# A change to a kernel

A Trainium2 kernel in raw Bass. Each change is traced through the code before it is run; then its result is given, and at the end why.

## The kernel

This version passes the check below. Parts that the changes do not touch are left out, as marked.

~~~python
from contextlib import ExitStack
import concourse.bass as bass
from concourse import mybir
F32 = mybir.dt.float32
F32R = mybir.dt.float32r
I32 = mybir.dt.int32
I16 = mybir.dt.int16
ALU = mybir.AluOpType
ACT = mybir.ActivationFunctionType
AX_X = mybir.AxisListType.X
P = 128
EPS = 1e-5
# ... lines 13 to 17 left out
    def times(self, a, b=0):
        c = a * self.k + b
        return c if self.i is None else self.i * (a * self.step) + c
# ... lines 21 to 23 left out
    def mod(self, n):
        assert self.step % n == 0
        return self.k % n
def wait(eng, sem, value):
    if not isinstance(value, int) or value > 0:
        eng.wait_ge(sem, value)
def gnn_moe_kernel(nc, x, src, dst, etype, basis, att, gate_w, root, bias,
                   moe_gate_wT, moe_gate_b, w1T, sb1, rb1, w2T, sb2, rb2, out):
    N, H = x.shape
    E = src.shape[0]
    KC = H // P
    QT = 4
    NB = basis[0].shape[0]
    R = att[0].shape[0]
    NE = rb1.shape[0]
    FH = w1T.shape[1]
    FC = FH // P
# ... lines 41 to 44 left out
    PW = 2 * P
# ... lines 46 to 49 left out
    ISUB = 120 // NB
# ... lines 51 to 70 left out
    w_dram = [nc.dram_tensor(f"w_dram{l}", (R * ISUB, P, H), F32, kind="Internal").ap() for l in range(2)]
    ctx = ExitStack()
    with ctx:
        base = nc.sbuf_base + (-nc.sbuf_base) % 64
        top = [base]
        def place(name, shape, dt=F32, at=None):
            size = 2 if dt == I16 else 4
            for n in shape[1:]:
                size *= n
            if at is None:
                at = top[0]
                top[0] = at + size + (-size) % 32
            return nc.alloc_sbuf_tensor_at(name, shape, dt, offset=at), at + size + (-size) % 32
        def sb(name, shape, dt=F32):
            return place(name, shape, dt)[0]
        ident = sb("ident", [P, P])
        ones_lower = sb("ones_lower", [P, PW])
        ones, lower = ones_lower[:, 0:P], ones_lower[:, P:PW]
        before = sb("before", [P, P])
# ... lines 90 to 103 left out
        mv = sb("mv", [P, 4, 2, 2])
        rstd = sb("rstd", [P, 4, 2])
        nmr = sb("nmr", [P, 4, 2])
        ebn = sb("ebn", [P, 4, 6])
        emv = sb("emv", [P, 4, 2])
        erstd = sb("erstd", [P, 4, 1])
        enmr = sb("enmr", [P, 4, 1])
        logit = sb("logit", [P, 4])
        gate = sb("gate", [P, 4])
        e_type = sb("e_type", [ER, EC], I32)
        e_src = sb("e_src", [ER, EC], I32)
        e_dst = sb("e_dst", [ER, EC], I32)
        e_rec = sb("e_rec", [ER, EC, 2], I32)
        e_zero = sb("e_zero", [ER, EC])
        e_scan = sb("e_scan", [ER, EC])
        e_f = sb("e_f", [ER, 4, EC])
        e_i = sb("e_i", [ER, 4, EC], I32)
        e_pos = sb("e_pos", [ER, EC], I32)
        e_iota = sb("e_iota", [ER, EC])
        n_col = sb("n_col", [P, 4], I32)
        minus_half = sb("minus_half", [P, 4])
        n_colf = sb("n_colf", [P, 4])
        t_iota = sb("t_iota", [P, NPAIR + 1])
        fill_rec = sb("fill_rec", [P, ET, 2], I32)
        zeros = sb("zeros", [P, H])
        gw = sb("gw", [P, KC, NE])
# ... lines 130 to 136 stand in the diff
        lo_row = sb("lo_row", [P, 1])
        common = top[0]
        w1h, e1 = place("w1h", [P, KC, FH], F32R, at=common)
        w1l, e2 = place("w1l", [P, KC, FH], F32R, at=e1)
        w2l, e3 = place("w2l", [P, FC, H], F32R, at=e2)
        w2h, e4 = place("w2h", [P, FC, H], F32R, at=e3)
        stage_w1, _ = place("stage_w1", [P, KC, FH], at=e1)
        stage_w2, _ = place("stage_w2", [P, FC, H], at=e2)
        root1h, a1 = place("root1h", [P, KC, H], F32R, at=common)
        root1l, a2 = place("root1l", [P, KC, H], F32R, at=a1)
        basis_t, a3 = place("basis_t", [BP, 2, 4, H], at=a2)
        wevac, a4 = place("wevac", [P, 2, 2, H], at=a3)
        th_b, a5 = place("th_b", [P, 2, H], F32R, at=a3)
        tl_b, a6 = place("tl_b", [P, 2, H], F32R, at=a5)
        assert a6 <= a4 and e3 <= a3 <= e4
        late = max(e4, a4)
        top[0] = late
        root2h, root2l = sb("root2h", [P, KC, H], F32R), sb("root2l", [P, KC, H], F32R)
        root2_end = top[0]
        wrh, wrl = sb("wrh", [P, R * ISUB, H], F32R), sb("wrl", [P, R * ISUB, H], F32R)
        m_at = top[0]
        row_src = sb("row_src", [P, ET * P], I16)
        stage0, s1 = place("stage0", [P, KC, H], at=m_at)
        assert s1 <= top[0]
        late_out, _ = place("late_out", [P, 2, H], at=m_at)
        xy_at = top[0]
        xin = sb("xin", [P, 4, 2, H])
        yout_at = top[0]
        yout = sb("yout", [P, 2, 2, H])
        xn_at = top[0]
        xn_a = sb("xn_a", [P, 2, H])
        th_a, tl_a = sb("th", [P, 2, H], F32R), sb("tl", [P, 2, H], F32R)
        xe_at = top[0]
        gx = sb("gx", [P, 6, H])
        xn_e = sb("xn_e", [P, 4, H])
        eh_at = top[0]
        eh, el = sb("eh", [P, 2, H], F32R), sb("el", [P, 2, H], F32R)
        same_at = top[0]
        same = sb("same", [P, 2, 2, PW], F32R)
        msg = sb("msg", [P, 4, H])
        stage1, s2 = place("stage1", [P, KC, H], at=xe_at)
        assert s2 <= top[0]
        scratch_at = top[0]
        scratch = sb("scratch", [P, H])
        assert top[0] <= nc.sbuf_usable_end, (top[0], nc.sbuf_usable_end)
        th, tl = (th_a, th_b), (tl_a, tl_b)
        xr, f1 = place("xr", [P, 2, QT, H], at=xe_at)
        cwt, f2 = place("cwt", [P, 2, QT * P], F32R, at=f1)
        tn, f3 = place("tn", [P, QT, H], at=eh_at)
        zr, f4 = place("zr", [P, 4, QT, H], at=root2_end)
        tth, f5 = place("tth", [P, 2, KC, QT * P], F32R, at=late)
        ttl, f6 = place("ttl", [P, 2, KC, QT * P], F32R, at=xy_at)
        gel, f7 = place("gel", [P, 2, QT * P], at=yout_at)
        gsc, f8 = place("gsc", [P, 2, QT * P], at=f7)
        gth, f9 = place("gth", [P, FC, QT * P], F32R, at=m_at)
        gtl, f10 = place("gtl", [P, FC, QT * P], F32R, at=xn_at)
        lgt, f11 = place("lgt", [P, QT * P], at=f10)
        assert f2 <= eh_at and f3 <= same_at and f4 <= m_at and f5 <= root2_end
        assert f6 <= yout_at and f8 <= xn_at and f9 <= xy_at and f11 <= xe_at
        top[0] = same_at
        gwp = sb("gwp", [P, KC, P], F32R)
        lgs = sb("lgs", [P, QT, NE])
        qbn = sb("qbn", [P, 2, QT, 6])
        qmv = sb("qmv", [P, 2, QT, 2])
        qrstd = sb("qrstd", [P, 2, QT])
        qnmr = sb("qnmr", [P, 2, QT])
        lg = sb("lg", [P, QT, NE])
        lg2 = sb("lg2", [P, QT, NE])
        mx = sb("mx", [P, QT])
        ex = sb("ex", [P, QT, NE])
        sm = sb("sm", [P, QT])
        rc = sb("rc", [P, QT])
        pr = sb("pr", [P, QT, NE])
        mx8 = sb("mx8", [P, QT, 8])
        topv = sb("topv", [P, QT, 8])
# ... lines 212 to 222 stand in the diff
        s_small = sem("small_loaded")
        s_root = [sem("root1_loaded"), sem("root2_loaded")]
        s_pool = sem("pool_consts")
        s_const = sem("consts_made")
        s_apart = [sem("vector_waited"), sem("gpsimd_waited")]
        s_zero_rows = sem("trash_rows_zeroed")
        s_chain = sem("vector_chain")
        s_rooth = sem("root_hi")
        s_rootl = sem("root_lo")
        s_cnt = sem("relation_counted")
        s_pos = sem("positions_known")
        s_fill = sem("records_filled")
        s_rec = sem("record_scattered")
        s_recl = sem("records_loaded")
        s_slots = sem("slots_unpacked")
        s_turned = sem("src_slots_turned")
        s_row16 = sem("src_rows_evacuated")
        s_srow = sem("src_rows_stored")
        s_srcb = sem("src_rows_broadcast")
        s_same = sem("same_known")
        s_sidx = sem("scatter_rows_known")
        s_xin = [sem(f"tile_pair_loaded{i}") for i in range(4)]
        s_stat = sem("stats_known")
        s_norm = sem("tile_normalised")
        s_tp = sem("transposed")
        s_hi = sem("hi_written")
# ... lines 249 to 285 left out
        s_sm2 = sem("moe_small_loaded")
        s_qs = sem("moe_small_made")
# ... lines 288 to 297 left out
        s_bc = sem("weight_spread")
        s_gs = sem("weighted")
# ... lines 300 to 308 left out
        s_ct = sem("weights_ready")
        s_dn = sem("down_done")
        s_oe = sem("out_written")
# ... lines 312 to 406 left out
        def tiles_of(q):
            return QLAST if q.i is None and q.k == NQ - 1 else QT
# ... lines 409 to 412 left out
        def _(sp):
# ... lines 414 to 418 left out
            def load_basis(layer, c):
                rows = basis[layer].rearrange("b (s i) o -> (b s) i o", s=ISUB)
                sl = slice(4 * c.k, 4 * c.k + 4) if c.i is None else bass.ds(c.times(4), 4)
                cg = c + CS * layer
                for q in (slice(0, BMAIN), slice(BMAIN, BP)):
                    sp.dma_start(basis_t[q, cg.mod(2), :, :], rows[q, sl, :]).then_inc(s_bin[cg.mod(2)], 16)
            def store_w(layer, u):
                ug = u + CS // 2 * layer
                wait(sp, s_wv, ug.times(2, 2))
                rows = w_dram[layer].rearrange("m (u c j) o -> u j m c o", c=2, j=4)
                for j in range(4):
                    if u.i is None:
                        dst_rows = rows[u.k, j]
                    else:
                        dst_rows = rows[bass.ds(u.times(1), 1), j].rearrange("u m c o -> m (u c) o")
                    sp.dma_start(dst_rows, wevac[32 * j:32 * j + R * ISUB, ug.mod(2), :, :]).then_inc(s_wst[ug.mod(2)], 16)
            def step(st):
# ... lines 436 to 464 left out
                if st.t.i is None and st.t.k - chunk_end(st.layer) in (-3, 1):
# ... lines 466 to 470 left out
                    rows = slice(4 * first, 4 * last)
                    sp.dma_start(wrl[rows, :, :].bitcast(F32),
                                 w_dram[st.layer].rearrange("m i o -> i m o")[rows]).then_inc(s_wl, 16)
# ... lines 474 to 481 left out
            def zero_late_rows(layer):
                for table, r in zero_rows[layer]:
                    n = min(P, N + PW - r)
                    sp.dma_start(table[r:r + n, :], zeros[0:n, :]).then_inc(s_zero_rows, 16)
# ... lines 486 to 490 left out
                sp.dma_start(stage_w2[:], w2T.rearrange("(c p) d -> p c d", p=P)).then_inc(s_stw, 16)
            for t, a in ((e_type, etype), (e_src, src), (e_dst, dst)):
                sp.dma_start(t[:], a.rearrange("(p c) -> p c", p=ER)).then_inc(s_edges, 16)
            load_pair(SA, Pos(0))
            sp.dma_start(stage0[:], root[0].rearrange("(k p) o -> p k o", p=P)).then_inc(s_root[0], 16)
            for l in range(2):
                sp.dma_start(bias_b[l][:], bias[l].rearrange("(a d) -> a d", a=1).to_broadcast([P, H])).then_inc(s_small, 16)
                for s in range(R):
                    sp.dma_start(gatew[l][:, s, :], gate_w[l][s].rearrange("d a -> a d").to_broadcast([P, H])).then_inc(s_small, 16)
            for g in range(1, 4):
                load_pair(SA, Pos(g))
            for c in range(2):
                load_basis(0, Pos(c))
            sp.dma_start(stage1[:], root[1].rearrange("(k p) o -> p k o", p=P)).then_inc(s_root[1], 16)
            sp.wait_ge(s_const, 1)
            sp.dma_start(records.rearrange("(p t) c -> p t c", p=P), fill_rec[:]).then_inc(s_fill, 16)
            zero_late_rows(0)
            sp.dma_start(gw[:], moe_gate_wT.rearrange("(k p) e -> p k e", p=P)).then_inc(s_sm2, 16)
            sp.dma_start(gbias[:], moe_gate_b.rearrange("(a e) -> a e", a=1).to_broadcast([P, NE])).then_inc(s_sm2, 16)
            sp.dma_start(b1[:, 0:1], sb1.rearrange("n (f a) -> (n f) a", a=1)).then_inc(s_sm2, 16)
            for c in range(1, FC):
                sp.dma_start(b1[:, c:c + 1], rb1[2 * c - 2:2 * c, :].rearrange("e (f a) -> (e f) a", a=1)).then_inc(s_sm2, 16)
            for i in range(3):
                sp.dma_start(b2[i * NR2:i * NR2 + NE, :], rb2).then_inc(s_sm2, 16)
                sp.dma_start(b2[i * NR2 + NE:(i + 1) * NR2, :], sb2).then_inc(s_sm2, 16)
            walk(sp, SA, step)
            flush_stores(SA)
# ... lines 518 to 523 stand in the diff
            def q_rows(table, q):
                if q.i is None and q.k == NQ - 1:
                    return table[N - QLAST * P:N, :].rearrange("(p j) d -> p j d", j=QLAST)
                groups = table[0:QT * P * (NQ - 1), :].rearrange("(q p j) d -> q p j d", p=P, j=QT)
                if q.i is None:
                    return groups[q.k]
                return groups[bass.ds(q.times(1), 1)].rearrange("q p j d -> p (q j) d")
            def q_tiles(q):
                return QLAST if q.i is None and q.k == NQ - 1 else QT
            def load_group(q):
                if q.i is None and q.k >= NQ:
                    return
                load_z(q)
                load_x(q)
            def load_z(q):
                n = q_tiles(q)
                wait(sp, s_ost[q.mod(4)], q.div(4).times(16))
                sp.dma_start(zr[:, q.mod(4), 0:n, :], q_rows(z, q)).then_inc(s_zin[q.mod(4)], 16)
            def load_x(q):
                n = q_tiles(q)
                wait(sp, s_zx, q.times(1, -1))
                sp.dma_start(xr[:, q.mod(2), 0:n, :], q_rows(x, q)).then_inc(s_xr[q.mod(2)], 16)
            def store_group(q):
                n = q_tiles(q)
                wait(sp, s_oe, q.times(QT, n))
                if n != QT:
# ... lines 550 to 572 left out
        def _(pool):
            pool.memset(ident[:], 0.0).then_inc(s_pool, 1)
            pool.memset(ones[:], 1.0).then_inc(s_pool, 1)
            pool.memset(zeros[:], 0.0).then_inc(s_pool, 1)
# ... lines 577 to 583 left out
            pool.memset(lo_row[:], 1.0).then_inc(s_pool, 1)
            pool.memset(minus_half[:], -0.5)
            pool.memset(b2lo[:], 0.0).then_inc(s_pool, 1)
            pool.memset(b2[:], 0.0).then_inc(s_pool, 1)
            pool.wait_ge(s_pool, 10)
            pool.affine_select(out=ident[:], in_=ident[:], compare_op=ALU.not_equal, fill=1.0, base=0,
# ... lines 590 to 596 left out
            pool.affine_select(out=lo_row[:], in_=lo_row[:], compare_op=ALU.is_ge, fill=0.0, base=-NR2,
                               pattern=[[0, 1]], channel_multiplier=1).then_inc(s_pool, 1)
            pool.wait_ge(s_pool, 15)
            pool.affine_select(out=lo_row[:], in_=lo_row[:], compare_op=ALU.is_ge, fill=0.0, base=2 * NR2 - 1,
                               pattern=[[0, 1]], channel_multiplier=-1).then_inc(s_pool, 1)
            picks = b2lo[:, :].rearrange("p (e f) -> p e f", f=64)
            pool.affine_select(out=picks, in_=picks, compare_op=ALU.not_equal, fill=1.0, base=0,
                               pattern=[[-1, NE], [0, 64]], channel_multiplier=1).then_inc(s_pool, 1)
            pool.wait_ge(s_pool, 17)
            pool.affine_select(out=picks, in_=picks, compare_op=ALU.not_equal, fill=1.0, base=-2 * NR2,
                               pattern=[[-1, NE], [0, 64]], channel_multiplier=1).then_inc(s_pool, 1)
            pool.wait_ge(s_pool, 18)
            pool.tensor_copy(sel[:], picks).then_inc(s_pool, 1)
            pool.wait_ge(s_pool, 19)
            pool.sem_inc(s_const, 1)
            for l in range(2):
                for r in range(R):
                    pool.dma_start(att_c[:, l, r:r + 1],
                                   att[l][r].rearrange("(b a) -> b a", a=1).to_broadcast([NB, ISUB])
                                   .rearrange("b (s a) -> b s a", a=1)).then_inc(s_recl, 16)
            def rstd_of(r, m, mean, var, key, index, done):
# ... lines 618 to 622 left out
                for i in range(n):
                    ins = pool.tensor_scalar(m[:, i:i + 1], mean[:, i:i + 1], r[:, i:i + 1], -1.0, ALU.mult, ALU.mult)
                ins.then_inc(done, 1)
# ... lines 626 to 658 left out
            pool.dma_start(row_src[:],
                           src_rows.rearrange("(a t) p -> a (t p)", a=1).to_broadcast([P, ET * P])).then_inc(s_srcb, 16)
# ... lines 661 to 722 left out
            def add_late2(g):
                rows, k = late2_buffer(g)
                pool.wait_ge(s_y, NT + 2 * g + 2)
                pool.dma_start(pair_rows(z, Pos(g), 2), rows, accum_op=ALU.add).then_inc(s_late2[k], 16)
# ... lines 727 to 731 left out
            def group_rstd(q):
                s, n = q.mod(2), tiles_of(q)
# ... lines 734 to 736 left out
            def add_x(q):
                n = tiles_of(q)
# ... lines 739 to 755 left out
        def _(act):
            act.wait_ge(s_root[0], 16)
            act.activation(root1h[:], stage0[:], ACT.Copy).then_inc(s_rooth, 1)
# ... lines 759 to 767 left out
            def hi(st):
# ... lines 769 to 771 left out
                f = ACT.Relu if st.layer else ACT.Copy
                act.activation(th_a[:, s, :], tpb[s][:], f).then_inc(s_hi, 1)
            def edge_hi(pr):
                for b in range(2):
                    wait(act, s_tp, pr.T + b + 1)
                    wait(act, s_mm, pr.T - 2)
                    act.activation(th[pr.own][:, b, :], tpb[(pr.T + b) % 2][:], ACT.Copy).then_inc(s_hi, 1)
# ... lines 779 to 791 left out
            def edge_gated(pr):
# ... lines 793 to 798 left out
                for j in range(2):
                    act.activation(eh[:, j, :], xn_e[:, s + j, :], ACT.Copy, scale=gate[:, s + j:s + j + 1]).then_inc(s_eh, 1)
            def message(pr, j):
# ... lines 802 to 804 left out
                act.activation(msg[:, e % 4, :], outb[(pr.T + j) % 2][:], ACT.Copy).then_inc(s_msg, 1)
            def w_evac(c):
# ... lines 807 to 810 left out
                act.activation(wevac[:, u.mod(2), c.mod(2), :], wb[c.mod(2)][:], ACT.Copy).then_inc(s_wv, 1)
            def w_hi(layer, m):
                act.wait_ge(s_wl, 32 * (layer + 1))
                act.activation(wrh[:, m, :], wrl[:, m, :].bitcast(F32), ACT.Copy).then_inc(s_wh, 1)
            def expert_hi(n):
                act.wait_ge(s_stw, 32)
                o, i = (w1h, stage_w1) if n < FC else (w2h, stage_w2)
                m = slice(512 * (n % FC), 512 * (n % FC) + 512)
                o, i = (t[:].rearrange("p k f -> p (k f)")[:, m] for t in (o, i))
                act.activation(o, i, ACT.Copy).then_inc(s_ewh, 1)
# ... lines 821 to 834 left out
            def step(st):
# ... lines 836 to 846 left out
                if st.t.i is None:
                    if st.phase == SA and st.t.k == 1:
                        act.wait_ge(s_root[1], 16)
                        act.activation(root2h[:], stage1[:], ACT.Copy).then_inc(s_rooth, 1)
# ... lines 851 to 876 left out
            def q_norm(q):
                n = tiles_of(q)
# ... lines 879 to 884 left out
            def q_hi(q, k):
                n = tiles_of(q)
# ... lines 887 to 889 left out
                act.activation(tth[:, q.mod(2), k, 0:n * P], tpb[k % 2][:, 0:n * P], ACT.Copy).then_inc(s_qth, 1)
            def gelu(q, c):
                n = tiles_of(q) * P
                u = 5 * q.k + c
                wait(act, s_up, q.times(FC, c + 1))
                wait(act, s_gl, q.times(FC, c - 1))
                act.activation(gel[:, u % 2, 0:n], outb[u % 2][:, 0:n], ACT.Gelu,
                               bias=b1[:, c:c + 1]).then_inc(s_ge, 1)
            def g_hi(q, c):
                n = tiles_of(q) * P
                if c == 0:
                    wait(act, s_ge, q.times(FC, 1))
                    wait(act, s_dn, q.times(QT))
                    source = gel[:, (5 * q.k) % 2, 0:n]
                else:
                    wait(act, s_gs, q.times(NE // 2, c))
                    source = gsc[:, (c - 1) % 2, 0:n]
                act.activation(gth[:, c, 0:n], source, ACT.Copy).then_inc(s_gh, 1)
            def q_exp(q):
                n = tiles_of(q)
                wait(act, s_l2, q.times(1, 1))
                act.activation(ex[:, 0:n, :], lg2[:, 0:n, :], ACT.Exp).then_inc(s_ex, 1)
            def q_logits(q):
                n = tiles_of(q) * P
                wait(act, s_lg, q.times(1, 1))
                act.activation(lgt[:, 0:n], bank[7][:, 0:n], ACT.Copy).then_inc(s_lgt, 1)
# ... lines 916 to 922 stand in the diff
                    gelu(q, c)
                    if c == 0:
                        g_hi(q, c)
                    if c < KC and not missing(nxt):
                        q_hi(nxt, c)
                    if c:
                        g_hi(q, c)
                if not missing(nxt):
                    q_logits(nxt)
                if not missing(q + 2):
                    q_norm(q + 2)
                if not missing(nxt):
                    q_exp(nxt)
                    q_weights(nxt)
            for i in range(LATE2):
                if i + 1 < LATE2:
                    hi(late2_steps[i + 1])
                if i < FC:
                    expert_hi(FC + i)
            q_norm(Pos(0))
            late2_added(act)
            for k in range(KC):
                q_hi(Pos(0), k)
            q_logits(Pos(0))
            q_exp(Pos(0))
            q_norm(Pos(1))
# ... lines 949 to 951 left out
        def _(pe):
            def product(out_ap, hi_t, lo_t, hi_m, lo_m, ks, start=True, stop=True):
                ks = list(ks)
                for k in ks:
                    for a, b in ((hi_t, hi_m), (lo_t, hi_m), (hi_t, lo_m)):
                        first = start and k == ks[0] and a is hi_t and b is hi_m
                        last = stop and k == ks[-1] and b is lo_m
                        ins = pe.matmul(out_ap, a(k), b(k), start=first, stop=last)
                return ins
            pe.wait_ge(s_const, 1)
            pe.wait_ge(s_cnt, 1)
            pe.matmul(cnt[0:ER, 0:1], before[0:ER, 0:ER], e_scan[:, EC - 1:EC], start=True, stop=True)
            pe.matmul(cnt[:, 1:2], ones[0:ER, :], e_scan[:, EC - 1:EC], start=True, stop=True).then_inc(s_cnt, 1)
            def transpose(st):
                s = st.T.mod(2)
                wait(pe, s_lo, st.T.times(1, -1))
                if st.layer == 0:
                    wait(pe, s_norm, st.n.times(1, 1))
                    source = xn_a[:, st.t.mod(2), :]
                else:
                    if st.t.mod(2) == 0:
                        wait(pe, s_xin[st.gg.mod(4)], st.gg.div(4).times(16, 16))
                    source = xin[:, st.gg.mod(4), st.t.mod(2), :]
                for k in range(KC):
                    ins = pe.transpose(tpb[s][:, k * P:(k + 1) * P], source[:, k * P:(k + 1) * P], ident[:])
                ins.then_inc(s_tp, 1)
            def edge_turn(pr):
                wait(pe, s_same, 2 * pr.U + 2)
                wait(pe, s_el, pr.e + 2)
                for b in range(2):
                    wait(pe, s_lo, pr.T + b - 1)
                    for k in (2 * b, 2 * b + 1):
                        o = tpb[(pr.T + b) % 2][:, (k % 2) * PW:(k % 2 + 1) * PW]
                        for j in range(2):
                            m = same[:, pr.U % 2, j, :]
                            pe.matmul(o, eh[:, j, k * P:(k + 1) * P], m, start=j == 0, stop=False)
                            ins = pe.matmul(o, el[:, j, k * P:(k + 1) * P], m, start=False, stop=j == 1)
                    ins.then_inc(s_tp, 1)
# ... lines 990 to 1014 left out
            def w_rows(c, layer):
                wait(pe, s_bin[c.mod(2)], c.div(2).times(32, 32))
                wait(pe, s_wv, c.times(1, -1))
                for j in range(4):
                    ins = pe.matmul(wb[c.mod(2)][32 * j:32 * j + 32, :], att_block[layer][:], basis_t[:, c.mod(2), j, :],
                                    start=True, stop=True, tile_position=(0, 32 * j))
                ins.then_inc(s_w, 1)
            def step(st):
                a1 = later(st, 1)
                lead = lead_in(st)
                if st.phase == SA and st.t.i is None and st.t.k == TURN_AT:
                    pe.wait_ge(s_slots, 2)
                    pe.transpose(bank[7][0:ET, 0:P], src_slot[:], ident[:]).then_inc(s_turned, 1)
# ... lines 1028 to 1058 left out
                pair_step(SD, u)
            transpose(late2_steps[0])
            for st in late2_steps:
                if not is_tail(st):
                    transpose(Step(SE, st.t + 1))
                multiply(st)
            scattered(pe, 1)
            pe.wait_ge(s_y, 2 * NT)
            pe.wait_ge(s_ewl, 2 * FC)
            pe.wait_ge(s_qs, 1)
            def q_transpose(q, k):
                n = tiles_of(q)
                if k == 0:
                    wait(pe, s_qn, q.times(QT, n))
                wait(pe, s_qtl, q.times(KC, k - 1))
                if k < 2:
                    wait(pe, s_oe, q.times(QT, k - 1 - QT))
                for j in range(n):
                    ins = pe.transpose(tpb[k % 2][:, j * P:(j + 1) * P], tn[:, j, k * P:(k + 1) * P], ident[:])
                ins.then_inc(s_qtp, 1)
            def up(q, c):
                n = tiles_of(q) * P
                u = 5 * q.k + c
                if c == 0:
                    wait(pe, s_qtl, q.times(KC, KC))
                wait(pe, s_ge, q.times(FC, c - 1))
# ... lines 1085 to 1100 stand in the diff
                        ins = pe.matmul(bank[7][:, 0:n], gwp[:, k, :], t[:, s, k, 0:n],
                                        start=k + part == 0, stop=k + part == KC)
                ins.then_inc(s_lg, 1)
            def logits_by_token(q):
                wait(pe, s_lgt, q.times(1, 1))
                for j in range(tiles_of(q)):
                    ins = pe.transpose(bank[7][:, j * P:(j + 1) * P], lgt[:, j * P:(j + 1) * P], ident[:])
                ins.then_inc(s_lgx, 1)
# ... lines 1109 to 1121 stand in the diff
                    ins = product(o, lambda k: gth[:, k, j * P:(j + 1) * P], lambda k: gtl[:, k, j * P:(j + 1) * P],
                                  lambda k: w2h[:, k, :], lambda k: w2l[:, k, :], [c], start=False, stop=c == FC - 1)
                ins.then_inc(s_dn, 1)
            def group(q):
                nxt = q + 1
# ... lines 1127 to 1138 stand in the diff
                        logits_by_token(nxt)
                if not missing(nxt):
                    transpose_weights(nxt)
            for k in range(KC):
                q_transpose(Pos(0), k)
            logits(Pos(0))
            up(Pos(0), 0)
            logits_by_token(Pos(0))
            up(Pos(0), 1)
            transpose_weights(Pos(0))
            walk_groups(pe, group)
        @block.vector
        def _(dve):
            chained = [0]
            def link(ins):
                chained[0] += 1
                ins.then_inc(s_chain, 1)
                dve.wait_ge(s_chain, chained[0])
            dve.wait_ge(s_edges, 48)
            dve.wait_ge(s_const, 1)
            link(dve.tensor_scalar(e_zero[:], e_type[:], 0, None, ALU.is_equal))
            dve.tensor_tensor_scan(e_scan[:], ones[0:ER, 0:EC], e_zero[:], 0.0, ALU.mult, ALU.add).then_inc(s_cnt, 1)
            dve.tensor_copy(e_rec[:, :, 0], e_src[:])
            link(dve.tensor_copy(e_rec[:, :, 1], e_dst[:]))
            dve.wait_ge(s_cnt, 2)
            dve.tensor_copy(n_colf[0:ER, 0:1], cnt[0:ER, 0:1])
            link(dve.tensor_copy(n_colf[:, 1:2], cnt[:, 1:2]))
            link(dve.tensor_copy(n_col[:, 0:1], n_colf[:, 1:2]))
            link(dve.tensor_scalar(n_col[:, 1:2], n_col[:, 0:1], PW - 1, None, ALU.add))
            link(dve.tensor_scalar(n_col[:, 2:3], n_col[:, 1:2], 8, None, ALU.logical_shift_right))
            link(dve.tensor_copy(n_colf[:, 2:3], n_col[:, 2:3]))
            dve.tensor_scalar(rel[:], t_iota[:], n_colf[:, 2:3], None, ALU.is_ge)
            link(dve.tensor_scalar(n_colf[:, 3:4], n_colf[:, 2:3], float(PW), None, ALU.mult))
            link(dve.tensor_tensor(e_f[:, 0, :], e_scan[:], e_zero[:], ALU.subtract))
            link(dve.tensor_scalar(e_f[:, 0, :], e_f[:, 0, :], n_colf[0:ER, 0:1], None, ALU.add))
            link(dve.tensor_tensor(e_f[:, 1, :], e_iota[:], e_f[:, 0, :], ALU.subtract))
            link(dve.tensor_scalar(e_f[:, 1, :], e_f[:, 1, :], n_colf[0:ER, 3:4], None, ALU.add))
            link(dve.tensor_tensor(e_f[:, 2, :], e_f[:, 0, :], e_f[:, 1, :], ALU.subtract))
            link(dve.tensor_tensor(e_f[:, 2, :], e_f[:, 2, :], e_zero[:], ALU.mult))
            link(dve.tensor_tensor(e_i[:, 0, :], e_f[:, 2, :], e_f[:, 1, :], ALU.add))
            dve.tensor_scalar(e_i[:, 1, :], e_i[:, 0, :], P - 1, None, ALU.bitwise_and)
            link(dve.tensor_scalar(e_i[:, 2, :], e_i[:, 0, :], 7, None, ALU.logical_shift_right))
# ... lines 1181 to 1183 left out
            link(dve.tensor_reduce(sub_mask[:], ident[0:BP, 0:BP].rearrange("p (b s) -> p s b", s=ISUB), AX_X, ALU.add))
            for l in range(2):
                link(dve.memset(att_block[l][:], 0.0))
                for r in range(R):
                    ins = dve.tensor_scalar(att_block[l][:, r * ISUB:(r + 1) * ISUB], sub_mask[:], att_c[:, l, r:r + 1],
                                            None, ALU.mult)
                link(ins)
# ... lines 1191 to 1200 left out
            def lo(st):
                wait(dve, s_hi, st.T.times(1, 1))
                s = st.T.mod(2)
                if st.layer:
                    ins = dve.scalar_tensor_tensor(out=tl_a[:, s, :], in0=tpb[s][:], scalar=0.0, in1=th_a[:, s, :].bitcast(F32),
                                                   op0=ALU.max, op1=ALU.subtract)
                else:
                    ins = dve.tensor_tensor(tl_a[:, s, :], tpb[s][:], th_a[:, s, :].bitcast(F32), ALU.subtract)
                ins.then_inc(s_lo, 1)
            def edge_turned_lo(pr):
                for b in range(2):
                    wait(dve, s_hi, pr.T + b + 1)
                    dve.tensor_tensor(tl[pr.own][:, b, :], tpb[(pr.T + b) % 2][:], th[pr.own][:, b, :].bitcast(F32),
                                      ALU.subtract).then_inc(s_lo, 1)
# ... lines 1215 to 1232 left out
            def edge_stats(pr):
# ... lines 1234 to 1241 left out
                s = slice(pr.two, pr.two + 2)
                dve.wait_ge(s_eag, pr.e + 2)
                dve.tensor_scalar(erstd[:, s, 0], emv[:, s, 1], EPS, None, ALU.add).then_inc(s_ers, 1)
            def edge_shift(pr):
                s = slice(pr.two, pr.two + 2)
# ... lines 1247 to 1258 left out
            def edge_lo(pr):
                for j in range(2):
                    s = pr.two + j
                    dve.wait_ge(s_eh, pr.e + j + 1)
                    dve.scalar_tensor_tensor(out=el[:, j, :], in0=xn_e[:, s, :], scalar=gate[:, s:s + 1],
                                             in1=eh[:, j, :].bitcast(F32), op0=ALU.mult, op1=ALU.subtract).then_inc(s_el, 1)
            def edge_same(pr):
                if pr.U > 1:
                    dve.wait_ge(s_tp, pr.T - 2 if pr.u > 1 else (pr.u + 1) * 2 + B0 + ET - 4)
                rows = row_src[:, pr.u * PW:(pr.u + 1) * PW]
                for j in range(2):
                    t = 2 * pr.u + j
                    dve.tensor_scalar(same[:, pr.U % 2, j, :], rows, src_slot[:, t:t + 1], None,
                                      ALU.is_equal).then_inc(s_same, 1)
            def w_lo(layer, m):
                dve.wait_ge(s_wh, R * ISUB * layer + m + 1)
                dve.tensor_tensor(wrl[:, m, :], wrl[:, m, :].bitcast(F32), wrh[:, m, :].bitcast(F32),
                                  ALU.subtract).then_inc(s_wlo, 1)
            def expert_lo(n):
                dve.wait_ge(s_ewh, n + 1)
                o, i, h = (w1l, stage_w1, w1h) if n < FC else (w2l, stage_w2, w2h)
                m = slice(512 * (n % FC), 512 * (n % FC) + 512)
                o, i, h = (t[:].rearrange("p k f -> p (k f)")[:, m] for t in (o, i, h))
                dve.tensor_tensor(o, i, h.bitcast(F32), ALU.subtract).then_inc(s_ewl, 1)
# ... lines 1283 to 1290 left out
            def scatter_rows():
                dve.wait_ge(s_dup, ET)
                link(dve.tensor_scalar(keep[:], dups[:], 0.5, None, ALU.is_lt))
                link(dve.tensor_tensor(dups[:], src_slot[:], trash_f[:], ALU.subtract))
                link(dve.tensor_tensor(dups[:], dups[:], keep[:], ALU.mult))
# ... lines 1296 to 1315 left out
            def step(st):
# ... lines 1317 to 1328 left out
                if st.t.i is None:
                    if st.phase == SA and st.t.k == 1:
                        dve.wait_ge(s_rooth, 2)
                        dve.tensor_tensor(root2l[:], stage1[:], root2h[:].bitcast(F32), ALU.subtract).then_inc(s_rootl, 1)
                    if st.phase == SA and st.t.k == TURN_AT + 1:
                        dve.wait_ge(s_turned, 1)
                        dve.tensor_copy(src_row16[:], bank[7][0:ET, 0:P]).then_inc(s_row16, 1)
                    if st.phase == SA and st.t.k == REPEATS_AT:
                        dve.wait_ge(s_srcb, 16)
                    if st.phase == SA and REPEATS_AT <= st.t.k < REPEATS_AT + ET // 3:
                        find_repeats(3 * (st.t.k - REPEATS_AT), 3)
                    if st.phase == SA and st.t.k == REPEATS_AT + ET // 3:
                        scatter_rows()
                    if 0 <= st.t.k - W_SPLIT_AT[st.layer] < R * ISUB // 2:
                        for m in range(2):
                            w_lo(st.layer, 2 * (st.t.k - W_SPLIT_AT[st.layer]) + m)
                if lead:
                    pair_step(*lead)
            for t in range(2):
                pair_stats(Step(SA, Pos(t)))
            dve.wait_ge(s_rooth, 1)
            dve.tensor_tensor(root1l[:], stage0[:], root1h[:].bitcast(F32), ALU.subtract).then_inc(s_rootl, 1)
            for t in range(2, 4):
                pair_stats(Step(SA, Pos(t)))
            lo(Step(SA, Pos(0)))
            walk(dve, SA, step)
            for u in range(NPAIR):
                pair_step(SB, u)
            lo(late_steps[0])
            for st in late_steps:
                if not is_tail(st):
                    lo(Step(SL, st.t + 1))
                y_out(st)
            lo(Step(SC, Pos(0)))
            walk(dve, SC, step)
# ... lines 1364 to 1370 stand in the diff
                link(dve.scalar_tensor_tensor(out=b2r[:], in0=b2lo[:], scalar=lo_row[:, 0:1], in1=b2r[:].bitcast(F32),
                                              op0=ALU.mult, op1=ALU.add))
            def router_tiles():
                scattered(dve, 1)
# ... lines 1375 to 1387 stand in the diff
                for j in js:
                    if j == 0:
                        wait(dve, s_zx, q.times(1, 1))
                    dve.bn_stats(qbn[:, s, j, :], zr[:, q.mod(4), j, :]).then_inc(s_qbn, 1)
                if done:
                    n = tiles_of(q)
                    wait_apart(dve, s_qbn, q.times(QT, n))
                    for j in range(n):
                        dve.bn_aggr(qmv[:, s, j, :], qbn[:, s, j, :]).then_inc(s_qag, 1)
            def q_lo(q, k):
                n, s = tiles_of(q) * P, q.mod(2)
                wait(dve, s_qth, q.times(KC, k + 1))
                dve.tensor_tensor(ttl[:, s, k, 0:n], tpb[k % 2][:, 0:n], tth[:, s, k, 0:n].bitcast(F32),
                                  ALU.subtract).then_inc(s_qtl, 1)
# ... lines 1402 to 1409 stand in the diff
                wait(dve, s_gh, q.times(FC, c + 1))
                source = gel[:, (5 * q.k) % 2, 0:n] if c == 0 else gsc[:, (c - 1) % 2, 0:n]
                dve.tensor_tensor(gtl[:, c, 0:n], source, gth[:, c, 0:n].bitcast(F32), ALU.subtract).then_inc(s_gl, 1)
            def steps(q, total):
                done = [0]
                def chain(ins, last=False):
                    done[0] += 1
                    ins.then_inc(s_rt, 1)
                    wait_apart(dve, s_rt, q.times(total, done[0]))
                return chain, done
            ROUTER = 14
            def route_a(q, chain):
                n = tiles_of(q)
                wait(dve, s_lgx, q.times(1, 1))
                parts = bank[7][:, 0:n * P].rearrange("p (j k e) -> p j e k", k=P // NE, e=NE)[:, :, :, 0:2]
                chain(dve.tensor_reduce(lgs[:, 0:n, :], parts, AX_X, ALU.add))
                chain(dve.tensor_tensor(lg[:, 0:n, :], lgs[:, 0:n, :],
                                        gbias[:].rearrange("p (a e) -> p a e", a=1).to_broadcast([P, n, NE]), ALU.add))
                chain(dve.tensor_reduce(mx[:, 0:n], lg[:, 0:n, :], AX_X, ALU.max))
                wait(dve, s_ex, q.times(1))
                dve.tensor_tensor(lg2[:, 0:n, :], lg[:, 0:n, :],
                                  mx[:, 0:n].rearrange("p (j a) -> p j a", a=1).to_broadcast([P, n, NE]),
                                  ALU.subtract).then_inc(s_l2, 1)
            def route_b(q, chain):
                n = tiles_of(q)
                wait(dve, s_ex, q.times(1, 1))
                chain(dve.tensor_reduce(sm[:, 0:n], ex[:, 0:n, :], AX_X, ALU.add))
                chain(dve.reciprocal(rc[:, 0:n], sm[:, 0:n]))
                chain(dve.tensor_tensor(pr[:, 0:n, :], ex[:, 0:n, :],
                                        rc[:, 0:n].rearrange("p (j a) -> p j a", a=1).to_broadcast([P, n, NE]), ALU.mult))
                for j in range(n):
                    ins = dve.max(mx8[:, j, :], pr[:, j, :])
                chain(ins)
                chain(dve.tensor_copy(topv[:, 0:n, 0:2], mx8[:, 0:n, 0:2]))
                for j in range(n):
                    ins = dve.match_replace(rest[:, j, :], topv[:, j, :], pr[:, j, :], 0.0)
                chain(ins)
# ... lines 1447 to 1455 stand in the diff
                zt = zr[:, q.mod(4), j, :]
                dve.tensor_tensor(zt, downb[j][:], zt, ALU.add).then_inc(s_oe, 1)
            def group(q):
                nxt, nn = q + 1, q + 2
                for c in range(FC):
                    if c:
                        weigh(q, c)
                    else:
                        g_lo(q, c)
                    if c < KC and not missing(nxt):
                        q_lo(nxt, c)
                    if c:
                        g_lo(q, c)
                    if not missing(nn) and c < tiles_of(nn):
                        q_stats(nn, [c], c == tiles_of(nn) - 1)
                chain, _ = steps(nxt, ROUTER)
                if not missing(nxt):
                    route_a(nxt, chain)
                q_out(q, 0)
                if not missing(nxt):
                    route_b(nxt, chain)
                for j in range(1, tiles_of(q)):
                    q_out(q, j)
            def add_first():
                dve.wait_ge(s_xr[0], 16)
                dve.wait_ge(s_zin[0], 16)
                for j in range(QT):
                    ins = dve.tensor_tensor(zr[:, 0, j, :], zr[:, 0, j, :], xr[:, 0, j, :], ALU.add)
                ins.then_inc(s_zx, 1)
            lo(late2_steps[0])
            for i, st in enumerate(late2_steps):
# ... lines 1487 to 1489 left out
                if i < FC:
                    expert_lo(FC + i)
                elif i == FC:
                    bias_rows()
                elif i == FC + 1:
                    router_tiles()
                elif i == FC + 2:
                    add_first()
                elif i == FC + 3:
# ... lines 1499 to 1502 left out
            chain, _ = steps(Pos(0), ROUTER)
            route_a(Pos(0), chain)
            q_stats(Pos(1), range(QT), True)
            route_b(Pos(0), chain)
# ... lines 1507 to 1535 left out
~~~

## The check

Each version is built for the chip and then run in the instruction-level simulator with its race detector on. The run must end, and the outputs must be finite and agree with the reference within bounds. A version can fail by a data race, a semaphore race, a deadlock, NaN or inf, wrong values, a read of memory that it has not written, or a refusal by the build. The simulator fills memory that was never written with NaN and refuses most reads of bytes that still belong to an earlier tile. The race detector takes semaphore waits and drains, with what follows from them, as order. Queue order serves between TensorE's matmuls and transposes, except in the row-tile case below; on another engine it does not order a compute instruction's write after an earlier compute instruction's read, whatever the distance. It also counts as data races, when nothing orders them, two engines on one PSUM bank and 32-partition quadrant, reads included; two matmuls from different row tiles of one tiling mode into one bank and quadrant; and two Pool instructions in which different Q7 cores both read or both write the same 16 partitions, the cores being counted from each operand's start partition. A wait on an engine's compute instruction covers its earlier compute instructions. Most reads of SBUF or PSUM bytes last written under another tensor's name are refused, padding included.

## Change 1, to the kernel above

~~~diff
--- before.py
+++ after.py
@@ -130,7 +130,9 @@
         gbias = sb("gbias", [P, NE])
         b1 = sb("b1", [P, FC])
         NR2 = NE + 2
+        sel_at = top[0]
         sel = sb("sel", [P, NE, 64], F32R)
+        sel_f, _ = place("sel_f", [P, NE, 64], at=sel_at)
         b2 = sb("b2", [P, H])
         b2lo = sb("b2lo", [P, H])
         b2r = sb("b2r", [P, H], F32R)
@@ -212,11 +214,12 @@
         rest = sb("rest", [P, QT, NE])
         cw = sb("cw", [P, QT, NE])
         cwh = sb("cwh", [P, QT, NE], F32R)
-        cw3 = sb("cw3", [P, QT, 3, NR2])
+        cw3 = sb("cw3", [P, QT, 4, P // 4])
         assert top[0] <= scratch_at, (top[0], scratch_at)
         bank = [ctx.enter_context(nc.psum_tensor(f"bank{i}", [P, 512], F32)) for i in range(8)]
         tpb, outb, wb, cnt = bank[0:2], bank[2:4], bank[4:6], bank[6]
         downb = [*wb, *tpb]
+        spreadb = [bank[7], *wb, cnt]
         def sem(name):
             return ctx.enter_context(nc.semaphore(name))
         s_edges = sem("edges_loaded")
@@ -518,6 +521,11 @@
             for c in range(2):
                 load_basis(1, Pos(c))
             zero_late_rows(1)
+            sp.wait_ge(s_sm2, 16 * (2 + FC + 6))
+            for r in range(1, 4):
+                rows = slice(32 * r, 32 * r + 32)
+                for t in (sel_f, b2, lo_row):
+                    sp.dma_start(t[rows], t[0:32]).then_inc(s_sm2, 16)
             walk(sp, SC, step)
             flush_stores(SC)
             load_experts()
@@ -916,7 +924,7 @@
             def q_weights(q):
                 n = tiles_of(q) * P
                 wait(act, s_cwt, q.times(1, 1))
-                act.activation(cwt[0:3 * NR2, q.mod(2), 0:n], bank[7][0:3 * NR2, 0:n], ACT.Copy).then_inc(s_ct, 1)
+                act.activation(cwt[:, q.mod(2), 0:n], bank[7][:, 0:n], ACT.Copy).then_inc(s_ct, 1)
             def group(q):
                 nxt = q + 1
                 for c in range(FC):
@@ -1085,16 +1093,20 @@
                 s = q.mod(2)
                 product(outb[u % 2][:, 0:n], lambda k: w1h[:, k, c * P:(c + 1) * P], lambda k: w1l[:, k, c * P:(c + 1) * P],
                         lambda k: tth[:, s, k, 0:n], lambda k: ttl[:, s, k, 0:n], range(KC)).then_inc(s_up, 1)
-            def spread(q, c):
+            def spread(q):
                 n = tiles_of(q) * P
-                if c == 1:
-                    wait(pe, s_ct, q.times(1, 1))
-                wait(pe, s_gs, q.times(NE // 2, c - 1))
-                pe.matmul(cnt[:, 0:n], sel[:, 2 * c - 2:2 * c, :].rearrange("p e f -> p (e f)"), cwt[:, q.mod(2), 0:n],
-                          start=True, stop=True).then_inc(s_bc, 1)
+                wait(pe, s_ct, q.times(1, 1))
+                wait(pe, s_gs, q.times(NE // 2))
+                wait(pe, s_oe, q.times(QT, 2 - QT))
+                for r in range(4):
+                    rows = slice(32 * r, 32 * r + 32)
+                    ins = pe.matmul(spreadb[r][:, 0:n], sel[rows, 2 * r:2 * r + 2, :].rearrange("p e f -> p (e f)"),
+                                    cwt[rows, q.mod(2), 0:n], start=True, stop=True)
+                ins.then_inc(s_bc, 1)
             def logits(q):
                 wait(pe, s_qtl, q.times(KC, KC))
                 wait(pe, s_ct, q.times(1))
+                wait(pe, s_gs, q.times(NE // 2, 1 - NE // 2))
                 n, s = tiles_of(q) * P, q.mod(2)
                 for k in range(KC):
                     for part, t in enumerate((tth, ttl)):
@@ -1109,13 +1121,17 @@
             def transpose_weights(q):
                 wait(pe, s_cw3, q.times(1, 1))
                 for j in range(tiles_of(q)):
-                    ins = pe.transpose(bank[7][0:3 * NR2, j * P:(j + 1) * P],
-                                       cw3[:, j, :, :].rearrange("p a b -> p (a b)"), ident[:])
+                    ins = pe.transpose(bank[7][:, j * P:(j + 1) * P],
+                                       cw3[:, j, :, :].rearrange("p r c -> p (r c)"), ident[:])
                 ins.then_inc(s_cwt, 1)
+            def biases(q):
+                wait(pe, s_oe, q.times(QT))
+                wait(pe, s_gs, q.times(NE // 2, 3))
+                for j in range(tiles_of(q)):
+                    rows = slice(32 * j, 32 * j + 32)
+                    pe.matmul(downb[j][:], cwt[rows, q.mod(2), j * P:(j + 1) * P], b2r[rows, :], start=True, stop=False)
             def down(q, j):
-                wait(pe, s_oe, q.times(QT, j - 3))
                 o = downb[j][:]
-                pe.matmul(o, cwt[:, q.mod(2), j * P:(j + 1) * P], b2r[:], start=True, stop=False)
                 for c in range(FC):
                     if j == 0:
                         wait(pe, s_gl, q.times(FC, c + 1))
@@ -1127,12 +1143,13 @@
                 for c in range(FC):
                     if q.i is not None or q.k or c > 1:
                         up(q, c)
-                    if c:
-                        spread(q, c)
+                    if c == 1:
+                        spread(q)
                     if c < KC and not missing(nxt):
                         q_transpose(nxt, c)
                 if not missing(nxt):
                     logits(nxt)
+                biases(q)
                 for j in range(tiles_of(q)):
                     down(q, j)
                     if j == 0 and not missing(nxt):
@@ -1364,7 +1381,7 @@
             for u in range(NPAIR):
                 pair_step(SD, u)
             def bias_rows():
-                dve.wait_ge(s_sm2, 16 * (2 + FC + 6))
+                dve.wait_ge(s_sm2, 16 * (2 + FC + 6 + 9))
                 link(dve.tensor_copy(b2r[:], b2[:]))
                 link(dve.tensor_tensor(b2lo[:], b2[:], b2r[:].bitcast(F32), ALU.subtract))
                 link(dve.tensor_tensor(b2lo[:], b2lo[:], b2r[:].bitcast(F32), ALU.subtract))
@@ -1375,13 +1392,13 @@
                 dve.memset(topv[:], -1.0)
                 for k in range(KC):
                     dve.tensor_copy(gwp[:, k, :], zeros[:, 0:P])
-                for i in range(2):
-                    ins = dve.tensor_copy(cwt[:, i, :], zeros[:])
-                link(ins)
+                dve.tensor_copy(cw3[:].rearrange("p j r c -> p (j r c)"), zeros[:])
+                dve.drain()
                 link(dve.tensor_copy(gwp[:, :, 0:NE], gw[:]))
                 dve.tensor_tensor(gwp[:, :, NE:2 * NE], gw[:], gwp[:, :, 0:NE].bitcast(F32), ALU.subtract)
-                dve.memset(cw3[:, :, 0:2, :], 1.0)
-                dve.memset(cw3[:, :, 2, :], 0.0).then_inc(s_qs, 1)
+                for i in range(2):
+                    ins = dve.memset(cw3[:, :, :, i * NR2 + NE:(i + 1) * NR2], 1.0)
+                ins.then_inc(s_qs, 1)
                 dve.wait_ge(s_qs, 1)
             def q_stats(q, js, done):
                 s = q.mod(2)
@@ -1402,8 +1419,9 @@
             def weigh(q, c):
                 n = tiles_of(q) * P
                 wait(dve, s_ge, q.times(FC, c + 1))
-                wait(dve, s_bc, q.times(NE // 2, c))
-                dve.tensor_tensor(gsc[:, (c - 1) % 2, 0:n], gel[:, (5 * q.k + c) % 2, 0:n], cnt[:, 0:n],
+                if c == 1:
+                    wait(dve, s_bc, q.times(1, 1))
+                dve.tensor_tensor(gsc[:, (c - 1) % 2, 0:n], gel[:, (5 * q.k + c) % 2, 0:n], spreadb[c - 1][:, 0:n],
                                   ALU.mult).then_inc(s_gs, 1)
             def g_lo(q, c):
                 n = tiles_of(q) * P
@@ -1447,9 +1465,11 @@
                 chain(dve.tensor_tensor(cw[:, 0:n, :], pr[:, 0:n, :], rest[:, 0:n, :], ALU.subtract))
                 chain(dve.tensor_copy(cwh[:, 0:n, :], cw[:, 0:n, :]))
                 wait(dve, s_cwt, q.times(1))
-                chain(dve.tensor_copy(cw3[:, 0:n, 0, 0:NE], cwh[:, 0:n, :].bitcast(F32)))
-                chain(dve.tensor_copy(cw3[:, 0:n, 1, 0:NE], cwh[:, 0:n, :].bitcast(F32)))
-                chain(dve.tensor_tensor(cw3[:, 0:n, 2, 0:NE], cw[:, 0:n, :], cwh[:, 0:n, :].bitcast(F32), ALU.subtract))
+                full, high = (t.rearrange("p j (a e) -> p j a e", a=1).to_broadcast([P, n, 4, NE])
+                              for t in (cw[:, 0:n, :], cwh[:, 0:n, :].bitcast(F32)))
+                chain(dve.tensor_copy(cw3[:, 0:n, :, 0:NE], high))
+                chain(dve.tensor_copy(cw3[:, 0:n, :, NR2:NR2 + NE], high))
+                chain(dve.tensor_tensor(cw3[:, 0:n, :, 2 * NR2:2 * NR2 + NE], full, high, ALU.subtract))
                 dve.sem_inc(s_cw3, 1)
             def q_out(q, j):
                 wait(dve, s_dn, q.times(QT, j + 1))
~~~

### Trace

1. The diff, in order.
   - Allocation: `sel_f` (F32) is placed at `sel_at`, the same bytes as `sel` (F32R).
   - `cw3` grows from `[P, QT, 3, NR2]` to `[P, QT, 4, 32]`. `spreadb` names bank 7, banks 4 and 5, and bank 6.
   - SP queue: wait on `s_sm2`, then nine DMAs copying rows 0:32 of `sel_f`, `b2` and `lo_row` to rows 32, 64 and 96, each +16.
   - ACT: `q_weights` copies all 128 partitions of bank 7.
   - PE: `spread(q)` does four row-tile matmuls. `logits` gains an `s_gs` wait. `transpose_weights` widens. `biases` is new, and `down` loses its wait and bias matmul.
   - PE group: order of spread, logits, biases, down.
   - DVE: `bias_rows` waits for nine more DMAs. `router_tiles` clears `cw3`, and the `cwt` zeroing goes. `weigh` reads `spreadb[c - 1]`. `route_b` writes four copies.

2. Sizes. The slices and banks give H = 512, KC = 4, NE = 8, NR2 = 10, FC = 5. `cw3` is 4·4·32·4 = 2048 bytes, up from 480. The region from `same_at` holds `same` (4096) and `msg` (8192) before `scratch_at`, so 12288 bytes. The router tensors sum to about 2048 (`gwp`) + 2048 (`cw3`) + some 1700 small ones. It fits. `sel_f` takes an explicit `at`, so `top` does not move.

3. The SP copies: order. `sp.wait_ge(s_const, 1)` was met earlier, after `pool.wait_ge(s_pool, 19)`, so `sel`, `lo_row` and the `b2` memset are complete. The wait `16 * (2 + FC + 6)` = 208 counts gw, gbias, five `b1` loads and six `b2` loads: 13·16 = 208. All thirteen must be complete, and the new increments come only after. No DMA reads a row that another new one writes: sources are rows 0:32, destinations 32 and up. `b2` rows 30 and 31 hold Pool's zeros. Order is closed.

4. The SP copies: who wrote the bytes, and under which name? The only writer of `sel` is `pool.tensor_copy(sel[:], picks)`, which writes all 128 partitions under `sel`. The first new DMA is `sp.dma_start(t[rows], t[0:32])` with `t = sel_f`, so it reads partitions 0 to 31 of a different tensor at the same address. No printed line writes `sel_f` before that. Its first write is the destination of this same DMA, rows 32:64. Can a bitcast explain it? Elsewhere a cross-type access keeps its tensor, as in `wrl[rows, :, :].bitcast(F32)`. Here a second allocation is made through `place`, so the name differs. The check refuses most reads of bytes last written under another tensor's name, and these bytes were last written under `sel`. The source is refused at r = 1.

5. The same fault in the other direction. In `spread`, `sel[rows, 2 * r:2 * r + 2, :]` for r = 1, 2, 3 reads partitions 32 to 127, last written under `sel_f`. The `r = 0` read is still under `sel`. So three of four matmuls would also meet bytes of another name, later in the run. `b2` and `lo_row` keep their own names and are clean.

6. `router_tiles`. `cw3` flattened is 512 elements, equal to `zeros`. After `dve.drain()` the memsets write columns 8:10 and 18:20 to 1.0, and columns 28:32 stay 0. The drain orders the overlap. All of `cw3` is written, and the transpose fills bank 7 on 128 partitions, so `cwt` is fully written by ACT; dropping its zeroing leaves no hole.

7. Values. Within each 32-row group, rows 0..7 hold high, 10..17 high, 20..27 the low part. `sel` has ones at row e and row 20 + e, giving high + low. `b2r` is replicated in four groups by the full-tile `bias_rows`, which waits for 22·16, so each group has the bias terms. Row tile r uses experts 2r and 2r+1, matching former c = r + 1. Values agree.

8. Banks in `spread`. Do bank 7 matmuls follow ACT's read? `s_ct` ≥ q+1 covers it. Banks 4 and 5 were read by `q_out(q-1, 0)` and `q_out(q-1, 1)`; the wait is 4q − 2, and q = 3 gives 10, which is 8 + 2, exactly those. Bank 6 needs weigh of q−1 complete: `s_gs` ≥ 4q. The four row tiles write four different banks. One increment on the last matmul serves the set, since the Trainium skill's TensorE page states that matmuls complete in program order.

9. `logits(nxt)` waits `s_gs` ≥ 4(q+1) − 3 = 4q + 1, so `weigh(q, 1)` has read bank 7. `biases(q)` waits 4q + 3, covering reads of banks 4 and 5 by c = 2 and 3, and `s_oe` ≥ 4q for all earlier `q_out`. Banks 0 and 1 had their `q_lo(nxt)` reads finished by the `s_qtl` wait in `logits(nxt)`; in the last group nothing new was transposed. The bias row tile and the following 128-row matmuls in a bank are of different tiling modes, with one open group per bank.

10. Deadlock check. In group q, DVE runs all four `weigh` before `route_a(nxt)`. PE needs only `s_gs` 4q + 1 and 4q + 3 before `down`, and neither depends on `route_a`. `q_out(q, 0)` follows `down(q, 0)`, after `logits_by_token`. No cycle is seen at q = 0, a middle q, or the last.

11. Operands. The broadcast sources on DVE have shape `[P, n, 4, 8]`, four dimensions, matching the `cw3` slices. Row tiles start at 0, 32, 64 and 96 on both operands, which the Trainium skill's TensorE page allows. No build refusal follows from the printed lines.

12. Weighing. Bank order, counts, values and space all close. The one fault is the alias: the `sel_f[0:32]` read of bytes written as `sel` happens on every schedule, before the SC walk and long before any changed matmul. The forecast is a refusal of that read as another tensor's data.

Verdict before the run: it reads memory that it has not written, or goes out of bounds (chance of passing: 10 in 100).

### Result

The version read memory that it had not written, or went out of bounds.

~~~text
RuntimeError: Attempt to read data for sbuf tensor sel_f_98 (id: 55) accessed memory that's potentially conflicting with
  - sel_97 (line 83, 
~~~

## Trying a fix

Step 4 found this fault: the DMA reading `sel_f[0:32]` (`sel_f_98`, id 55) meets bytes written as `sel_97`; the message is cut after line 83. Step 5's reverse read needs curing too. `b2lo` still holds the F32 picks, so replicate there and round into `sel`.

~~~diff
--- before.py
+++ after.py
@@ -131,7 +131,5 @@
         b1 = sb("b1", [P, FC])
         NR2 = NE + 2
-        sel_at = top[0]
         sel = sb("sel", [P, NE, 64], F32R)
-        sel_f, _ = place("sel_f", [P, NE, 64], at=sel_at)
         b2 = sb("b2", [P, H])
         b2lo = sb("b2lo", [P, H])
@@ -525,5 +523,5 @@
             for r in range(1, 4):
                 rows = slice(32 * r, 32 * r + 32)
-                for t in (sel_f, b2, lo_row):
+                for t in (b2lo, b2, lo_row):
                     sp.dma_start(t[rows], t[0:32]).then_inc(s_sm2, 16)
             walk(sp, SC, step)
@@ -1383,4 +1381,5 @@
             def bias_rows():
                 dve.wait_ge(s_sm2, 16 * (2 + FC + 6 + 9))
+                dve.tensor_copy(sel[:], b2lo[:].rearrange("p (e f) -> p e f", f=64))
                 link(dve.tensor_copy(b2r[:], b2[:]))
                 link(dve.tensor_tensor(b2lo[:], b2[:], b2r[:].bitcast(F32), ALU.subtract))
~~~

Both aliased reads go: the DMAs stay within `b2lo`, and DVE rewrites all of `sel` under its own name before `s_qs` admits PE. The count stays at nine DMAs. The linked `b2r` copy that follows also completes the `b2lo` read before its overwrite. The remaining risk is the untested part, mainly row tiles in banks 4 and 5; their waits recount correctly, so passing is likely. Chance of passing: 82 in 100.

The patched version passed the check.

The run confirms that the patched version passes the check; it was not run on a chip. The patch cures the alias and keeps the replication and the row tiles. It gives up a little: one added DVE copy, with `sel` written a second time. Pool could instead select the picks for all four row groups before `pool.tensor_copy(sel[:], picks)`. No hunk was tested alone.

## Why change 1 failed

The rule comes from the stated check: most reads of bytes last written under another tensor's name are refused, the DMA's source read here among them, even where the address and the bytes are right. Before the change these bytes had the one name `sel`, from Pool's write to the reads in `spread`.

A chip would not be harmed by this, by the code: both views are 4-byte, same shape and same address, source and destination are both F32, and SP waits for `s_const`, which Pool raises after `pool.wait_ge(s_pool, 19)`. The failing version on a chip: not run.

The trace in hindsight. Step 4 decided it and holds. Step 3's count holds too: 2 + 5 + 6 = 13 loads, 13·16 = 208. Step 5's reverse fault was not reached in the failing run, and the patched version lacks it, since DVE writes all of `sel` under that name. The passing run agrees, in the simulator, with the bank, count and space results of steps 2 and 6 to 11: the patch leaves those lines as they were, apart from the `sel_f` allocation in step 2, which it removes, and one copy added in `bias_rows`. The "only" in step 10 passes over other waits before `down`, such as the one in `biases` on `s_oe` at 4q; that one counts earlier groups alone, so the step's conclusion stands. Step 2's H, NE, KC and FC are inferred, as the shapes are not printed.

To carry over. When a change places a second tensor at an existing tensor's address, check under which name the bytes were last written before each read. In this kernel `b2lo` still held the same values in F32, so the rows could be copied there and then written to `sel` under its own name.
